# A change to a kernel

A Trainium2 kernel in raw Bass. Each change is traced through the code before it is run; then its result is given, and at the end why.

## The inputs

From the reference program:

~~~python
kernel_name = 'mk_seq_preln_d1_jaxref_r4_00af31'
~~~

The reference program's inputs, by name, type and shape:

~~~text
L0_attn_x: float32 [4, 2048, 256]
L0_attn_Wq: float32 [256, 256]
L0_attn_bq: float32 [256]
L0_attn_Wk: float32 [256, 256]
L0_attn_bk: float32 [256]
L0_attn_Wv: float32 [256, 256]
L0_attn_bv: float32 [256]
L0_attn_Wo: float32 [256, 256]
L0_attn_bo: float32 [256]
L0_ffn_W_r: float32 [256, 256]
L0_ffn_W_k: float32 [256, 256]
L0_ffn_W_v: float32 [256, 256]
L0_ffn_mu_r: float32 [256]
L0_ffn_mu_k: float32 [256]
~~~

## The kernel

This version passes the check below. Parts that the changes do not touch are left out, as marked.

~~~python
from contextlib import ExitStack
import concourse.bass as bass
from concourse import mybir
F32 = mybir.dt.float32
F16 = mybir.dt.float16
I32 = mybir.dt.int32
ALU = mybir.AluOpType
ACT = mybir.ActivationFunctionType
AX = mybir.AxisListType
P = 128
B, N, C, H = 4, 2048, 256, 16
D = C // H
KH = C // P
TB = 512
TT = TB // P
BLOCKS = B * N // TB
BPB = N // TB
G = 4
UNITS = B * H // G
QB = N // TB
ITS = UNITS * QB
CH = N // P
KB = N // TB
PARTS = 2
PAIRS = ((0, 0), (1, 0), (0, 1))
SR = len(PAIRS) * D
MR = SR + PARTS
HALF = P // 2
GP = G // 2
QRING = 4
OUTPUTS = 2 * G
STORES = 4 + 4
GAIN = 2.0 ** 8
SCALE = float(D) ** 0.5 / GAIN
SHIFT_UNIT = 2.0 ** 14
EPS = 1e-5
RSQRT_SEED = float(0x5F3759DF)
DMA = 16
class Steps:
    CREDIT = 2
    def __init__(self, sem, names):
        self.sem, self.names = sem, names
    def start(self, eng):
        eng.sem_inc(self.sem, self.CREDIT * len(self.names))
    def done(self, ins):
        ins.then_inc(self.sem, 1)
    def done_alone(self, eng):
        eng.sem_inc(self.sem, 1)
    def value(self, block, name):
        return (block + self.CREDIT) * len(self.names) + self.names.index(name) + 1
    def wait(self, eng, block, name):
        eng.wait_ge(self.sem, self.value(block, name))
LN_STEPS = ([f"stats{t}" for t in range(TT)] + ["all stats"] + [f"meanvar{t}" for t in range(TT)] +
            ["eps", "shift", "seed"] + [f"newton{n}{s}" for n in range(3) for s in "abc"] +
            [f"norm{t}" for t in range(TT)])
def settle(eng, sem):
    eng.sem_inc(sem, 1)
def layernorm(dve, steps, blk, x, xn, stats, mv, w, ready=None):
    ve, half, y, t, z = (w[:, n, :] for n in range(5))
# ... lines 60 to 78 left out
        steps.done(dve.scalar_tensor_tensor(out=z, in0=t, scalar=-0.5, in1=ve, op0=ALU.mult, op1=ALU.mult))
        steps.wait(dve, blk, f"newton{n}b")
        steps.done(dve.scalar_tensor_tensor(out=y, in0=z, scalar=1.5, in1=y, op0=ALU.add, op1=ALU.mult))
# ... lines 82 to 89 left out
    pool.affine_select(out=ident[:, :], in_=ident[:, :], compare_op=ALU.not_equal, fill=1.0, base=0,
                       pattern=[[-1, P]], channel_multiplier=1).then_inc(sem, 1)
class AttendInputs:
    K_INC, Q_INC, V_INC = DMA * len(PAIRS), DMA * len(PAIRS) * 2, DMA
    def __init__(self, ctx, nc, q_d, k_d, v_d):
        self.q_d, self.k_d, self.v_d = q_d, k_d, v_d
        self.ks = ctx.enter_context(nc.sbuf_tensor("a_ks", [P, 2, GP, N], F16))
        self.qs = ctx.enter_context(nc.sbuf_tensor("a_qs", [P, QRING, GP * TB], F16))
        self.v_in = ctx.enter_context(nc.sbuf_tensor("a_vin", [P, 2, CH, G * D], F32))
        self.s_k = ctx.enter_context(nc.semaphore("a_s_k"))
        self.s_q = ctx.enter_context(nc.semaphore("a_s_q"))
        self.s_v = ctx.enter_context(nc.semaphore("a_s_v"))
        self.s_unit = ctx.enter_context(nc.semaphore("a_s_unit"))
        self.s_wr = [ctx.enter_context(nc.semaphore(f"p_s_wr{s}")) for s in range(2)]
    def set_unit(self, pool):
        for par in range(2):
            pool.memset(self.ks[par * HALF + 32:par * HALF + 64, :, :, :], SHIFT_UNIT).then_inc(self.s_unit, 1)
            pool.wait_ge(self.s_unit, par + 1)
    def load_k(self, sp, piece):
        g = piece % G
        for r, (_, a) in enumerate(PAIRS):
            row = (g % 2) * HALF + r * D
            sp.dma_start(self.ks[row:row + D, (piece // G) % 2, g // 2, :],
                         self.k_d[piece // H, (piece // (H // KH)) % KH, a,
                                  bass.ds((piece % (H // KH)) * D, D), :]).then_inc(self.s_k, DMA)
    def load_q(self, sp, it):
        seq, grp, qb = it // (G * QB), (it // QB) % G, it % QB
        src = self.q_d[seq * QB + qb, grp // 2, :, bass.ds((grp % 2) * G * D, G * D), :].rearrange(
            "a (u e d) t -> a e d u t", e=2, d=D)
        for par in range(2):
            for r, (a, _) in enumerate(PAIRS):
                row = par * HALF + r * D
                sp.dma_start(self.qs[row:row + D, it % QRING, :].rearrange("p (u t) -> p u t", u=GP),
                             src[a, par]).then_inc(self.s_q, DMA)
    def load_v(self, sp, piece):
        c = (piece % G) * (CH // G)
        sp.dma_start(self.v_in[:, (piece // G) % 2, bass.ds(c, CH // G), :],
                     self.v_d[piece // G, :, bass.ds(c, CH // G), :]).then_inc(self.s_v, DMA)
    def first(self, sp, n):
        if n == 0:
            sp.wait_ge(self.s_unit, 2)
        else:
            sp.wait_ge(self.s_k, self.K_INC * n)
            sp.wait_ge(self.s_q, self.Q_INC * min(n, QRING - 1))
            sp.wait_ge(self.s_v, self.V_INC * n)
        self.load_k(sp, n)
        if n < QRING - 1:
            self.load_q(sp, n)
        self.load_v(sp, n)
class MixInputs:
    HH = H // KH
    N_IN = (HH + 2) * KH
    W = H * N // P
    NW = 4 + 3 + 1
    def __init__(self, ctx, nc, x, num_d, den_d, rden_d, bv, woT, bo, wrT, wkT, wvT, mu_r, mu_k):
        def sb(name, shape):
            return ctx.enter_context(nc.sbuf_tensor(name, shape, F32))
        def sem(name):
            return ctx.enter_context(nc.semaphore(name))
        def two(name, shape):
            return [sb(f"m_{name}{s}", shape) for s in range(2)]
        self.x_v = x.rearrange("b (m t p) c -> (b m) p t c", p=P, t=TT)
        self.num_d, self.den_d, self.rden_d = num_d, den_d, rden_d
        self.weights = {"o": woT, "r": wrT, "k": wkT, "v": wvT}
        self.columns = {"bv": bv, "mr": mu_r, "mk": mu_k}
        self.bo = bo
        self.w_sb = {n: sb(f"m_w{n}", [P, KH, C]) for n in "orkv"}
        self.col = {n: sb(f"m_{n}", [P, KH]) for n in ("bv", "mr", "mk")}
        self.bo_sb = sb("m_bo", [P, C])
        self.x_sb = two("x", [P, TT, C])
        self.num, self.rden, self.hT = (two(n, [P, KH, TB]) for n in ("num", "rden", "hT"))
        self.den, self.inv = sb("m_den", [P, B, self.W]), sb("m_inv", [P, B, self.W])
        self.o_sb = sb("a_o", [P, TB])
        self.s_w, self.s_gate, self.s_inv = sem("m_s_w"), sem("m_s_gate"), sem("m_s_inv")
        self.s_den, self.s_rden = ([sem(f"m_s_{n}{seq}") for seq in range(B)] for n in ("den", "rden"))
        self.s_in = [sem(f"m_s_in{s}") for s in range(2)]
        self.s_num = sem("a_s_out")
        self.ln = Steps(sem("m_s_ln"), ["x10", "x11"] + LN_STEPS)
        self.pf = Steps(sem("m_s_pf"), ["proj0", "proj"])
        self.gf = Steps(sem("m_s_gf"), ["h0", "h1", "xb"])
        self.af = Steps(sem("m_s_af"), ["bias0", "bias1"])
    def by_seq(self, t, seq):
        return t[seq].rearrange("h (a w) -> (h a) w", w=self.W)
# ... lines 173 to 213 left out
            self.gf.wait(ac, blk, f"h{k}")
            self.af.done(ac.activation(self.hT[n % 2][:, k, :], self.hT[n % 2][:, k, :], ACT.Identity,
                                       bias=self.col["bv"][:, k:k + 1]))
def stage_project(nc, psum, x, wqT, wkT, wvT, bq, bk, q_d, k_d, v_d, ahead):
    with ExitStack() as ctx:
        def sb(name, shape, dt):
            return ctx.enter_context(nc.sbuf_tensor(name, shape, dt))
        def sem(name):
            return ctx.enter_context(nc.semaphore(name))
# ... lines 223 to 225 left out
        scaled = sb("p_sb", [P, 2 * KH], F32)
# ... lines 227 to 233 left out
        xnT = [sb(f"p_xnT{s}", [P, KH, TB], F32) for s in range(2)]
        full = [sb(f"p_full{s}", [P, 4, TB], F32) for s in range(2)]
        parts = [sb(f"p_parts{s}", [P, 4, PARTS, TB], F16) for s in range(2)]
        v_sb = [sb(f"p_v{s}", [P, TT, C], F32) for s in range(2)]
        stats = sb("p_stats", [P, TT, 6], F32)
        mv = sb("p_mv", [P, TT, 2], F32)
        work = sb("p_work", [P, 5, TT], F32)
        s_w = sem("p_s_w")
        s_id = sem("p_s_id")
        s_sq, s_sum, s_gain = sem("p_s_sq"), sem("p_s_sum"), sem("p_s_gain")
        s_gate = sem("p_s_gate")
        s_x = [sem(f"p_s_x{s}") for s in range(2)]
        s_wr = ahead.s_wr
        jobs = [("q", 0), ("q", 1), ("k", 0), ("k", 1)]
        ln = Steps(sem("p_s_ln"), LN_STEPS)
        pe = Steps(sem("p_s_pe"), [f"{n}{h}" for n, h in jobs] + ["v0", "v1"])
        pt = Steps(sem("p_s_pt"), ["turned0", "turned1"])
        act = Steps(sem("p_s_act"), ["xnT0", "xnT1"])
        av = Steps(sem("p_s_av"), [f"{s}{n}{h}" for n, h in jobs for s in ("full_", "part0_")] + ["v0", "v1"])
        least = Steps(sem("p_s_least"), [f"part1_{n}{h}" for n, h in jobs])
        x_v = x.rearrange("b (m t p) c -> (b m) p t c", p=P, t=TT)
        block = ctx.enter_context(nc.Block())
        @block.sync
        def _(sp):
            def load(s, blk):
                sp.dma_start(x_sb[s][:, :, :], x_v[blk, :, :, :]).then_inc(s_x[s], DMA)
            def store(s, blk):
                av.wait(sp, blk, "v1")
                settle(sp, s_gate)
                seq, tb = blk // BPB, blk % BPB
                for n in range(4):
                    sp.dma_start(v_d[seq * 4 + n, :, bass.ds(tb * TT, TT), :],
                                 v_sb[s][:, :, n * G * D:(n + 1) * G * D]).then_inc(s_wr[s], DMA)
                for j, (n, h) in enumerate(jobs):
                    least.wait(sp, blk, f"part1_{n}{h}")
                    settle(sp, s_gate)
                    dst = (q_d[blk, h] if n == "q" else
                           k_d[seq, h, :, :, bass.ds(tb * TB, TB)])
                    sp.dma_start(dst.rearrange("a p t -> p a t"), parts[s][:, j, :, :]).then_inc(s_wr[s], DMA)
            for s in range(2):
                sp.sem_inc(s_wr[s], DMA)
                load(s, s)
            for n, src in (("q", wqT), ("k", wkT), ("v", wvT)):
                sp.dma_start(w_sb[n][:, :, :], src.rearrange("(k p) n -> p k n", p=P)).then_inc(s_w, DMA)
            for n, src in enumerate((bq, bk)):
                sp.dma_start(bias[:, n * KH:(n + 1) * KH], src).then_inc(s_w, DMA)
            with sp.Fori(0, BLOCKS // 2 - 1) as turn:
                for s in range(2):
                    blk = turn * 2 + s
                    ln.wait(sp, blk, f"norm{TT - 1}")
                    settle(sp, s_gate)
                    load(s, blk + 2)
                    store(s, blk)
            for s in range(2):
                blk = BLOCKS - 2 + s
                av.wait(sp, blk - 1, "v1")
                settle(sp, s_gate)
                ahead.first(sp, s)
                store(s, blk)
        @block.gpsimd
        def _(pool):
            least.start(pool)
            make_identity(pool, ident, s_id)
            pool.memset(ones[:, :], 1.0).then_inc(s_id, 1)
            pool.wait_ge(s_id, 3)
            ahead.set_unit(pool)
            with pool.Fori(0, BLOCKS // 2) as turn:
                for s in range(2):
                    for j, (n, h) in enumerate(jobs):
                        av.wait(pool, turn * 2 + s, f"part0_{n}{h}")
                        least.done(pool.tensor_tensor(parts[s][:, j, 1, :], full[s][:, j, :],
                                                      parts[s][:, j, 0, :], ALU.subtract))
        @block.vector
        def _(dve):
            ln.start(dve)
            def gains():
                square, r, e, u = (ratio[:, n, :] for n in range(4))
                dve.wait_ge(s_w, DMA * 5)
                dve.tensor_tensor(bound[:, :], bias[:, :], bias[:, :], ALU.mult).then_inc(s_gain, 1)
                dve.wait_ge(s_gain, 1)
                dve.wait_ge(s_sum, 1)
                dve.scalar_tensor_tensor(out=bound[:, :], in0=psum[:, 7, 0:2 * KH], scalar=float(C),
                                         in1=bound[:, :], op0=ALU.mult, op1=ALU.add).then_inc(s_gain, 1)
                dve.wait_ge(s_gain, 2)
                dve.tensor_scalar(bound[:, :], bound[:, :], 1e-30, 1e30, ALU.max, ALU.min).then_inc(s_gain, 1)
                dve.wait_ge(s_gain, 3)
                dve.reciprocal(square, bound[:, 0:KH]).then_inc(s_gain, 1)
                dve.wait_ge(s_gain, 4)
                dve.tensor_tensor(r, square, bound[:, KH:2 * KH], ALU.mult).then_inc(s_gain, 1)
                dve.wait_ge(s_gain, 5)
                dve.tensor_scalar(r, r, 1e-36, 1e36, ALU.max, ALU.min).then_inc(s_gain, 1)
                dve.wait_ge(s_gain, 6)
                dve.tensor_scalar(e.bitcast(I32), r.bitcast(I32), 23, None, ALU.logical_shift_right
                                  ).then_inc(s_gain, 1)
                dve.wait_ge(s_gain, 7)
                dve.tensor_scalar(u.bitcast(I32), e.bitcast(I32), 1.0, None, ALU.add).then_inc(s_gain, 1)
                dve.wait_ge(s_gain, 8)
                dve.tensor_scalar(e.bitcast(I32), u.bitcast(I32), 2, None, ALU.logical_shift_right
                                  ).then_inc(s_gain, 1)
                dve.wait_ge(s_gain, 9)
                dve.tensor_scalar(gain[:, 0:KH].bitcast(I32), e.bitcast(I32), 99.0, 2.0 ** 23, ALU.add, ALU.mult
                                  ).then_inc(s_gain, 1)
                dve.tensor_scalar(u.bitcast(I32), e.bitcast(I32), -1.0, 163.0, ALU.mult, ALU.add
                                  ).then_inc(s_gain, 1)
                dve.wait_ge(s_gain, 11)
                dve.tensor_scalar(gain[:, KH:2 * KH].bitcast(I32), u.bitcast(I32), 2.0 ** 23, None, ALU.mult
                                  ).then_inc(s_gain, 1)
                dve.wait_ge(s_gain, 12)
                dve.tensor_tensor(scaled[:, :], bias[:, :], gain[:, :], ALU.mult).then_inc(s_gain, 1)
            def norm(blk, s, turn):
                dve.wait_ge(s_x[s], DMA * (turn + 1))
                layernorm(dve, ln, blk, x_sb[s], xn[s], stats, mv, work)
            def pair(turn, last):
                for s in range(2):
                    blk = turn * 2 + s
                    if not (last and s):
                        norm(blk + 1, 1 - s, turn + s)
            norm(0, 0, 0)
            gains()
            with dve.Fori(0, BLOCKS // 2 - 1) as turn:
                pair(turn, False)
            pair(BLOCKS // 2 - 1, True)
# ... lines 356 to 409 left out
        def _(ac):
            act.start(ac)
            av.start(ac)
            ac.wait_ge(s_w, DMA * 5)
            for n in range(2):
                ac.activation(w_sq[:, n, :, :], w_sb["qk"[n]][:, :, :], ACT.Square).then_inc(s_sq, 1)
            def keep_turned(blk, s):
                for h in range(KH):
                    pt.wait(ac, blk, f"turned{h}")
                    act.done(ac.copy(xnT[s][:, h, :], psum[:, h, :]))
            def keep_v(blk, s, half):
                pe.wait(ac, blk, f"v{half}")
                av.done(ac.copy(v_sb[s][:, 2 * half:2 * half + 2, :].rearrange("p t c -> p (t c)"),
                                psum[:, 6 + half, :]))
            def pair(turn, last):
                for s in range(2):
                    blk = turn * 2 + s
                    ac.wait_ge(s_wr[s], DMA * (STORES * turn + 1))
                    for j, (n, h) in enumerate(jobs):
                        pe.wait(ac, blk, f"{n}{h}")
                        col = "qk".index(n) * KH + h
                        av.done(ac.activation(full[s][:, j, :], psum[:, 2 + j, :], ACT.Identity,
                                              bias=scaled[:, col:col + 1], scale=gain[:, col:col + 1]))
                        av.done(ac.activation(parts[s][:, j, 0, :], psum[:, 2 + j, :], ACT.Identity,
                                              bias=scaled[:, col:col + 1], scale=gain[:, col:col + 1]))
                    keep_v(blk, s, 0)
                    if not (last and s):
                        keep_turned(blk + 1, 1 - s)
                    keep_v(blk, s, 1)
            keep_turned(0, 0)
            ac.wait_ge(s_gain, 13)
            with ac.Fori(0, BLOCKS // 2 - 1) as turn:
                pair(turn, False)
            pair(BLOCKS // 2 - 1, True)
def stage_attend(nc, psum, num_d, den_d, inputs, ahead):
    AHEAD = 5
    LEAD = CH + AHEAD
    STEPS = ITS * CH
    ST, O, RING, NRING = 0, 4, 5, 3
    CHAIN = 4
    TURN_J, TURN_I = 2, 2
    with ExitStack() as ctx:
        def sb(name, shape, dt):
            return ctx.enter_context(nc.sbuf_tensor(name, shape, dt))
        def sem(name):
            return ctx.enter_context(nc.semaphore(name))
        ks, qs, v_in = inputs.ks, inputs.qs, inputs.v_in
        v_st = sb("a_vst", [P, CH, G, 32], F32)
        p_sb = sb("a_p", [P, 2, G, TB], F32)
        o_sb = ahead.o_sb
        ident = sb("a_ident", [P, P], F16)
        mx = sb("a_mx", [P, G * TT, KB], F32)
        m = sb("a_m", [P, G * TT], F32)
        m_parts = sb("a_mparts", [P, PARTS, G * TT], F16)
# ... lines 464 to 466 left out
        s_k, s_q, s_v = inputs.s_k, inputs.s_q, inputs.s_v
        s_vc = sem("a_s_vc")
        s_st = sem("a_s_st")
        s_exp = sem("a_s_exp")
        s_sp = sem("a_s_sp")
        s_mx = sem("a_s_mx")
        s_ch = sem("a_s_ch")
        s_mr = sem("a_s_mr")
        s_pv = sem("a_s_pv")
        s_oe = sem("a_s_oe")
        s_out = ahead.s_num
        K_INC, Q_INC, V_INC = inputs.K_INC, inputs.Q_INC, inputs.V_INC
        M_INC, OUT_INC = DMA * PARTS * 2, DMA * OUTPUTS
        def after(eng, sem, value):
            if value > 0:
                eng.wait_ge(sem, value)
        def turn_at(pit):
            return (pit + 1) * CH + TURN_J
        def slot(j, i):
            turns = (j - TURN_J + (i >= TURN_I)  - 1) // CH if j >= TURN_J else 0
            return 4 * j + i + max(turns, 0)
        def turn_slot(pit):
            return 4 * min(turn_at(pit), STEPS) + (TURN_I if pit + 1 < ITS else 0) + pit
        def bank(n):
            return RING + n % NRING
        def peak_of(j):
            pit, ps = j // CH, j % CH
            return pit, ps // 8, (ps // 2) % TT, ps % 2
        block = ctx.enter_context(nc.Block())
        @block.sync
        def _(sp):
            def rows(it):
                sp.wait_ge(s_mx, turn_slot(it) + 1)
                for a in range(PARTS):
                    for par in range(2):
                        row, src = par * HALF + SR + a, (a * 2 + par) * GP * TT
                        sp.dma_start(qs[row:row + 1, it % QRING, :].rearrange("o (n p) -> o n p", p=P),
                                     m_rows[src:src + GP * TT, :]).then_inc(s_mr, DMA)
            def out(it):
                sp.wait_ge(s_oe, it + 1)
                seq, grp, qb = it // (G * QB), (it // QB) % G, it % QB
                for g in range(G):
                    head, row = grp * G + g, 32 * g
                    sp.dma_start(num_d[bass.ds(head * D, D), bass.ds(seq * N + qb * TB, TB)],
                                 o_sb[row:row + D, :]).then_inc(s_out, DMA)
                    sp.dma_start(den_d[seq, bass.ds(head, 1), bass.ds(qb * TB, TB)],
                                 o_sb[row + D:row + D + 1, :]).then_inc(s_out, DMA)
            def body(it):
                sp.wait_ge(s_st, it * 2 * CH + 1)
                sp.wait_ge(s_vc, (it // QB) * CH + CH)
                if it + G < ITS:
                    inputs.load_k(sp, it + G)
                    inputs.load_v(sp, it + G)
                if it + QRING - 1 < ITS:
                    inputs.load_q(sp, it + QRING - 1)
                if it + 1 < ITS:
                    rows(it + 1)
                sp.wait_ge(s_k, K_INC * min(it + G + 1, ITS))
                sp.wait_ge(s_v, V_INC * min(it + G + 1, ITS))
                sp.wait_ge(s_q, Q_INC * min(it + QRING, ITS))
                out(it)
            sp.sem_inc(s_out, DMA)
            for n in range(2, G):
                inputs.first(sp, n)
            for s in range(2):
                sp.wait_ge(inputs.s_wr[s], DMA * (STORES * (BLOCKS // 2) + 1))
            rows(0)
            for it in range(ITS):
                if it == ITS - 2:
                    ahead.load_constants(sp)
                    for seq in range(B - 1):
                        ahead.load_sums(sp, seq)
                if it == ITS - 1:
                    for seq in range(B - 1):
                        ahead.store_inverse(sp, seq)
                    for n in range(2):
                        sp.wait_ge(ahead.s_rden[0], DMA)
                        ahead.load(sp, n, n)
                body(it)
        @block.gpsimd
        def _(pool):
            ahead.gf.start(pool)
            make_identity(pool, ident, s_id)
            pool.memset(v_st[:, :, :, :], 0.0).then_inc(s_one, 1)
            pool.wait_ge(s_one, 1)
            pool.memset(v_st[:, :, :, D:D + 1], 1.0).then_inc(s_one, 1)
            pool.wait_ge(s_one, 2)
            for u in range(UNITS):
                for c in range(CH):
                    if c % (CH // G) == 0:
                        pool.wait_ge(s_v, V_INC * (u * G + c // (CH // G) + 1))
                    after(pool, s_pv, (u * QB - 1) * CH + c + 1)
                    pool.tensor_copy(v_st[:, c, :, 0:D],
                                     v_in[:, u % 2, c, :].rearrange("p (g d) -> p g d", g=G)).then_inc(s_vc, 1)
            pool.wait_ge(ahead.s_w, DMA * ahead.NW)
            for n in range(2):
                ahead.heads(pool, n, n)
        @block.scalar
        def _(ac):
            ahead.af.start(ac)
            def exp(it, c):
                after(ac, s_pv, it * CH + c - 1)
                for half in range(2):
                    ac.wait_ge(s_st, it * 2 * CH + 2 * c + half + 1)
                    ac.activation(p_sb[:, c % 2, 2 * half:2 * half + 2, :],
                                  psum[:, ST + 2 * half:ST + 2 * half + 2, :], ACT.Exp,
                                  scale=SCALE).then_inc(s_exp, 1)
            def keep_output(it):
                ac.wait_ge(s_pv, it * CH + CH)
                ac.wait_ge(s_out, it * OUT_INC + DMA)
                ac.copy(o_sb[:, :], psum[:, O, :]).then_inc(s_oe, 1)
            for it in range(ITS):
                for c in range(CH):
                    exp(it, c)
                    if c == 0 and it:
                        keep_output(it - 1)
            ac.wait_ge(ahead.s_w, DMA * ahead.NW)
            ahead.add_bias(ac, 0, 0)
            keep_output(ITS - 1)
        @block.vector
        def _(dve):
            def chain(pit, k):
                if k == 0:
                    dve.wait_ge(s_mx, slot(pit * CH + CH - 1, 3) + 1)
                    ins = dve.tensor_reduce(m[:, :], mx[:, :, :], AX.X, ALU.max)
                elif k == 1:
                    dve.wait_ge(s_ch, pit * CHAIN + 1)
                    ins = dve.tensor_scalar(m[:, :], m[:, :], -1.0 / SHIFT_UNIT, None, ALU.mult)
                elif k == 2:
                    dve.wait_ge(s_ch, pit * CHAIN + 2)
                    ins = dve.tensor_copy(m_parts[:, 0, :], m[:, :])
                else:
                    dve.wait_ge(s_ch, pit * CHAIN + 3)
                    ins = dve.tensor_tensor(m_parts[:, 1, :], m[:, :], m_parts[:, 0, :], ALU.subtract)
                ins.then_inc(s_ch, 1)
            def keep_rows(pit):
                n = turn_slot(pit)
                dve.wait_ge(s_sp, n + 1)
                after(dve, s_mr, M_INC * pit)
                dve.tensor_copy(m_rows[:, :], psum[0:PARTS * G * TT, bank(n), 0:P // 2].bitcast(F16)
                                ).then_inc(s_mx, 1)
            ahead.ln.start(dve)
            for j in range(STEPS):
                pit, pair, t, half = peak_of(j)
                for i in range(4):
                    if pit and (j % CH, i) == (TURN_J, TURN_I):
                        keep_rows(pit - 1)
                    n = slot(j, i)
                    if pit and (j % CH, i) == (0, 0):
                        dve.wait_ge(s_ch, (pit - 1) * CHAIN + 1)
                    dve.wait_ge(s_sp, n + 1)
                    par, kb = i % 2, 2 * half + i // 2
                    dve.tensor_reduce(mx[:, (par * GP + pair) * TT + t, kb:kb + 1], psum[:, bank(n), :],
                                      AX.X, ALU.max).then_inc(s_mx, 1)
                    if pit and j % CH == 0 and i < CHAIN - 1:
                        chain(pit - 1, i + 1)
                if j % CH == CH - 1:
                    chain(pit, 0)
            for k in range(1, CHAIN):
                chain(ITS - 1, k)
            keep_rows(ITS - 1)
            for seq in range(B - 1):
                ahead.invert(dve, seq)
        @block.tensor
        def _(te):
            def scores(it, c, pair):
                after(te, s_exp, (it * CH + c - 1) * 2 + pair + 1)
                for par in range(2):
                    row = par * HALF
                    mm = te.matmul(psum[:, ST + 2 * pair + par, :],
                                   ks[row:row + MR, (it // QB) % 2, pair, c * P:(c + 1) * P],
                                   qs[row:row + MR, it % QRING, pair * TB:(pair + 1) * TB], start=True, stop=True)
                mm.then_inc(s_st, 1)
            def peaks(j, i):
                pit, pair, t, half = peak_of(j)
                kb, at = 2 * half + i // 2, pair * TB + t * P
                if pit and (j % CH, i) == (TURN_J, TURN_I):
                    turn(pit - 1)
                after(te, s_mx, slot(j, i + 1) + 1 - NRING)
                for par in range(2):
                    row = par * HALF
                    te.matmul(psum[:, bank(slot(j, i + par)), :], qs[row:row + SR, pit % QRING, at:at + P],
                              ks[row:row + SR, (pit // QB) % 2, pair, kb * TB:(kb + 1) * TB],
                              start=True, stop=True).then_inc(s_sp, 1)
            def turn(pit):
                n = turn_slot(pit)
                te.wait_ge(s_ch, CHAIN * (pit + 1))
                te.wait_ge(s_mx, n + 1 - NRING)
                te.transpose(psum[0:PARTS * G * TT, bank(n), 0:P // 2].bitcast(F16),
                             m_parts[:, :, :].rearrange("p a n -> p (a n)"), ident[:, :]).then_inc(s_sp, 1)
            def loaded(j):
                pit, ps = j // CH, j % CH
                if ps == 0:
                    te.wait_ge(s_q, Q_INC * (pit + 1))
                if pit % QB == 0 and ps in (0, 8):
                    te.wait_ge(s_k, K_INC * (pit + (2 if ps == 0 else 4)))
            def times_v(it, c):
                te.wait_ge(s_exp, (it * CH + c) * 2 + 2)
                te.wait_ge(s_vc, (it // QB) * CH + c + 1)
                if c == 0:
                    after(te, s_oe, it)
                for g in range(G):
                    mm = te.matmul(psum[32 * g:32 * g + 32, O, :], v_st[:, c, g, :],
                                   p_sb[:, c % 2, g, :], start=(c == 0), stop=(c == CH - 1))
                mm.then_inc(s_pv, 1)
            ahead.pf.start(te)
            te.wait_ge(s_id, 2)
# ... lines 674 to 677 left out
            for n in range(STEPS):
                it, c, j = n // CH, n % CH, n + LEAD
                if c == 0:
                    te.wait_ge(s_mr, M_INC * (it + 1))
                scores(it, c, 0)
                if j < STEPS:
                    loaded(j)
                    peaks(j, 0)
                scores(it, c, 1)
                if n:
                    times_v((n - 1) // CH, (n - 1) % CH)
                if j < STEPS:
                    peaks(j, 2)
                if j == turn_at(ITS - 1):
                    turn(ITS - 1)
            times_v(ITS - 1, CH - 1)
def stage_mix(nc, psum, inputs, out):
    with ExitStack() as ctx:
        def sb(name, shape, dt):
            return ctx.enter_context(nc.sbuf_tensor(name, shape, dt))
        def sem(name):
            return ctx.enter_context(nc.semaphore(name))
# ... lines 700 to 714 left out
        s_id, s_gate = sem("m_s_id"), inputs.s_gate
# ... lines 716 to 720 left out
        at = Steps(sem("m_s_at"), ["xT0", "xT1"])
# ... lines 722 to 734 left out
        def uses(blk):
            return blk // 2
        @block.sync
        def _(sp):
            def back(blk, n):
                gb.wait(sp, blk, "y")
                settle(sp, s_gate)
                sp.dma_start(out_v[blk, :, :, :], y[n % 2][:, :, :]).then_inc(s_out[n % 2], DMA)
            for s in range(2):
                sp.sem_inc(s_out[s], DMA)
            def turn(blk, n):
                if there(blk + 3):
                    inputs.load(sp, blk + 3, n + 3)
                back(blk, n)
            sp.wait_ge(inputs.s_num, DMA * (OUTPUTS * ITS + 1))
            inputs.load_sums(sp, B - 1)
            for seq in range(1, B - 1):
                sp.wait_ge(inputs.s_rden[seq], DMA)
            inputs.load(sp, 2, 2)
            inputs.store_inverse(sp, B - 1)
            sp.wait_ge(inputs.s_rden[B - 1], DMA)
            turns(sp, turn)
            for s in range(2):
                sp.wait_ge(s_out[s], DMA * (BLOCKS // 2 + 1))
        @block.gpsimd
        def _(pool):
            gb.start(pool)
            make_identity(pool, ident, s_id)
            def turn(blk, n):
                s = n % 2
                ab.wait(pool, blk, "relu")
                pb_.wait(pool, blk - 1, "v")
                gb.done(pool.tensor_tensor(ka[:, :, :], kr[:, :, :], kr[:, :, :], ALU.mult))
                if there(blk + 2):
                    inputs.heads(pool, blk + 2, n + 2)
                vy.wait(pool, blk, "gated")
                gb.done(pool.tensor_tensor(y[s][:, :, :], y[s][:, :, :], x1[n % BPB][:, :, :], ALU.add))
            turns(pool, turn)
        @block.scalar
        def _(ac):
            for steps in (at, ab):
                steps.start(ac)
            def keep_turned(blk, n):
                for k in range(KH):
                    pf_t.wait(ac, blk, f"turned{k}")
                    vb.wait(ac, blk - 1, "prev")
                    at.done(ac.copy(xT[n % 2][:, k, 1:TB + 1], psum[:, 2 + k, :]))
            def turn(blk, n):
                s = n % 2
                pb_.wait(ac, blk, "k")
                gb.wait(ac, blk - 1, "sq")
                ab.done(ac.activation(kr[:, :, :], psum[:, 4:6, :], ACT.Relu))
                pb_.wait(ac, blk, "r")
                vy.wait(ac, blk - 2, "gated")
                ab.done(ac.activation(gate[s][:, :, :].rearrange("p t c -> p (t c)"),
                                      psum[:, 6:8, :].rearrange("p a c -> p (a c)"), ACT.Sigmoid))
                if there(blk + 1):
                    keep_turned(blk + 1, n + 1)
                if there(blk + 2):
                    inputs.add_bias(ac, blk + 2, n + 2)
            inputs.add_bias(ac, 1, 1)
            keep_turned(0, 0)
            turns(ac, turn)
        @block.vector
        def _(dve):
            for steps in (vb, vy):
                steps.start(dve)
            def front(blk, n):
                s = n % 2
                gf.wait(dve, blk, "xb")
                if n:
                    gb.wait(dve, blk - 3, "y")
                pf_t.wait(dve, blk - 1, "turned1")
                for b in range(2):
                    pf.wait(dve, blk, ("proj0", "proj")[b])
                    ln.done(dve.tensor_tensor(x1[n % BPB][:, 2 * b:2 * b + 2, :].rearrange("p t c -> p (t c)"),
                                              psum[:, b, :],
                                              x_sb[s][:, 2 * b:2 * b + 2, :].rearrange("p t c -> p (t c)"),
                                              ALU.add))
                layernorm(dve, ln, blk, x1[n % BPB], xn, stats, mv, work, ready=["x10", "x10", "x11", "x11"])
                at.wait(dve, blk, "xT1")
                if n % BPB == 0:
                    vb.done(dve.memset(xT[s][:, :, 0:1], 0.0))
                else:
                    vb.done(dve.tensor_copy(xT[s][:, :, 0:1], xT[1 - s][:, :, TB:TB + 1]))
                vb.wait(dve, blk, "prev")
                vb.done(dve.tensor_tensor(diff[:, :, :], xT[s][:, :, 1:TB + 1], xT[s][:, :, 0:TB],
                                          ALU.subtract))
                vb.wait(dve, blk, "diff")
                pb_.wait(dve, blk - 2, "r")
                for name, dst, mu in (("xk", xk, "mk"), ("xr", xr, "mr")):
                    for k in range(KH):
                        vb.done(dve.scalar_tensor_tensor(out=dst[s][:, k, :], in0=diff[:, k, :],
                                                         scalar=col[mu][:, k:k + 1], in1=xT[s][:, k, 0:TB],
                                                         op0=ALU.mult, op1=ALU.add))
            def back(blk, n):
                s = n % 2
                pb_.wait(dve, blk, "v")
                ab.wait(dve, blk, "gate")
                dve.wait_ge(s_out[s], DMA * (uses(blk) + 1))
                vy.done(dve.tensor_tensor(y[s][:, :, :].rearrange("p t c -> p (t c)"),
                                          psum[:, 4:6, :].rearrange("p a c -> p (a c)"),
                                          gate[s][:, :, :].rearrange("p t c -> p (t c)"), ALU.mult))
            def turn(blk, n):
                if there(blk + 1):
                    front(blk + 1, n + 1)
                back(blk, n)
            front(0, 0)
            inputs.invert(dve, B - 1)
            turns(dve, turn)
# ... lines 845 to 885 left out
            def turn(blk, n):
                if there(blk + 1):
                    proj(blk + 1, n + 1)
                products(blk, n)
                if there(blk + 1):
                    turned(blk + 1, n + 1)
                value(blk, n)
# ... lines 893 to 896 left out
def build(nc, a):
    dram = nc.dram_tensor
    q_d = dram("q_parts", (BLOCKS, KH, PARTS, P, TB), F16).ap()
    k_d = dram("k_parts", (B, KH, PARTS, P, N), F16).ap()
    v_d = dram("v_rows", (UNITS, P, CH, G * D), F32).ap()
    num_d = dram("numerators", (C, B * N), F32).ap()
    den_d = dram("denominators", (B, H, N), F32).ap()
    rden_d = dram("inverse_denominators", (B, H, N), F32).ap()
    with ExitStack() as ctx:
        psum = ctx.enter_context(nc.psum_tensor("psum", [P, 8, TB], F32))
        attend_inputs = AttendInputs(ctx, nc, q_d, k_d, v_d)
        mix_inputs = MixInputs(ctx, nc, a["x"], num_d, den_d, rden_d, a["bv"], a["woT"], a["bo"], a["fwrT"],
                               a["fwkT"], a["fwvT"], a["mu_r"], a["mu_k"])
        stage_project(nc, psum, a["x"], a["wqT"], a["wkT"], a["wvT"], a["bq"], a["bk"], q_d, k_d, v_d,
                      attend_inputs)
        stage_attend(nc, psum, num_d, den_d, attend_inputs, mix_inputs)
        stage_mix(nc, psum, mix_inputs, a["out"])
def kernel(L0_attn_x, L0_attn_Wq, L0_attn_bq, L0_attn_Wk, L0_attn_bk, L0_attn_Wv, L0_attn_bv,
# ... lines 915 to 925 left out
    a = {n: nc.dram_tensor(n, w.shape, mybir.dt.from_np(w.dtype), kind="ExternalInput").ap()
         for n, w in arrays.items()}
    a["out"] = nc.dram_tensor("out", (B, N, C), F32, kind="ExternalOutput").ap()
# ... lines 929 to 931 left out
~~~

## The check

Each version is built for the chip and then run in the instruction-level simulator with its race detector on. The run must end, and the outputs must be finite and agree with the reference within bounds. A version can fail by a data race, a semaphore race, a deadlock, NaN or inf, wrong values, a read of memory that it has not written, or a refusal by the build. The simulator fills memory that was never written with NaN and refuses most reads of bytes that still belong to an earlier tile.

## Change 1, to the kernel above

~~~diff
--- before.py
+++ after.py
@@ -29,10 +29,11 @@
 GP = G // 2
 QRING = 4
 OUTPUTS = 2 * G
-STORES = 4 + 4
+STORES = 4 + 4 + 2
 GAIN = 2.0 ** 8
 SCALE = float(D) ** 0.5 / GAIN
 SHIFT_UNIT = 2.0 ** 14
+LEAST = -3.0e38
 EPS = 1e-5
 RSQRT_SEED = float(0x5F3759DF)
 DMA = 16
@@ -90,9 +91,10 @@
     pool.affine_select(out=ident[:, :], in_=ident[:, :], compare_op=ALU.not_equal, fill=1.0, base=0,
                        pattern=[[-1, P]], channel_multiplier=1).then_inc(sem, 1)
 class AttendInputs:
-    K_INC, Q_INC, V_INC = DMA * len(PAIRS), DMA * len(PAIRS) * 2, DMA
-    def __init__(self, ctx, nc, q_d, k_d, v_d):
-        self.q_d, self.k_d, self.v_d = q_d, k_d, v_d
+    K_INC, Q_INC, V_INC = DMA * len(PAIRS) * 2, DMA * len(PAIRS) * 2, DMA
+    def __init__(self, ctx, nc, q_d, k_d, kd_d, v_d):
+        self.q_d, self.k_d, self.kd_d, self.v_d = q_d, k_d, kd_d, v_d
+        self.kd = ctx.enter_context(nc.sbuf_tensor("a_kd", [P, 2, GP, TB], F16))
         self.ks = ctx.enter_context(nc.sbuf_tensor("a_ks", [P, 2, GP, N], F16))
         self.qs = ctx.enter_context(nc.sbuf_tensor("a_qs", [P, QRING, GP * TB], F16))
         self.v_in = ctx.enter_context(nc.sbuf_tensor("a_vin", [P, 2, CH, G * D], F32))
@@ -112,6 +114,9 @@
             sp.dma_start(self.ks[row:row + D, (piece // G) % 2, g // 2, :],
                          self.k_d[piece // H, (piece // (H // KH)) % KH, a,
                                   bass.ds((piece % (H // KH)) * D, D), :]).then_inc(self.s_k, DMA)
+            sp.dma_start(self.kd[row:row + D, (piece // G) % 2, g // 2, :],
+                         self.kd_d[piece // H, (piece // (H // KH)) % KH, a,
+                                   bass.ds((piece % (H // KH)) * D, D), TB:2 * TB]).then_inc(self.s_k, DMA)
     def load_q(self, sp, it):
         seq, grp, qb = it // (G * QB), (it // QB) % G, it % QB
         src = self.q_d[seq * QB + qb, grp // 2, :, bass.ds((grp % 2) * G * D, G * D), :].rearrange(
@@ -214,7 +219,7 @@
             self.gf.wait(ac, blk, f"h{k}")
             self.af.done(ac.activation(self.hT[n % 2][:, k, :], self.hT[n % 2][:, k, :], ACT.Identity,
                                        bias=self.col["bv"][:, k:k + 1]))
-def stage_project(nc, psum, x, wqT, wkT, wvT, bq, bk, q_d, k_d, v_d, ahead):
+def stage_project(nc, psum, x, wqT, wkT, wvT, bq, bk, q_d, k_d, kd_d, v_d, ahead):
     with ExitStack() as ctx:
         def sb(name, shape, dt):
             return ctx.enter_context(nc.sbuf_tensor(name, shape, dt))
@@ -234,6 +239,8 @@
         xnT = [sb(f"p_xnT{s}", [P, KH, TB], F32) for s in range(2)]
         full = [sb(f"p_full{s}", [P, 4, TB], F32) for s in range(2)]
         parts = [sb(f"p_parts{s}", [P, 4, PARTS, TB], F16) for s in range(2)]
+        apart = sb("p_apart", [P, TB // 2], F32)
+        kd_parts = [sb(f"p_kd{s}", [P, KH, PARTS, TB // 2], F16) for s in range(2)]
         v_sb = [sb(f"p_v{s}", [P, TT, C], F32) for s in range(2)]
         stats = sb("p_stats", [P, TT, 6], F32)
         mv = sb("p_mv", [P, TT, 2], F32)
@@ -241,7 +248,7 @@
         s_w = sem("p_s_w")
         s_id = sem("p_s_id")
         s_sq, s_sum, s_gain = sem("p_s_sq"), sem("p_s_sum"), sem("p_s_gain")
-        s_gate = sem("p_s_gate")
+        s_gate, s_settled = sem("p_s_gate"), sem("p_s_settled")
         s_x = [sem(f"p_s_x{s}") for s in range(2)]
         s_wr = ahead.s_wr
         jobs = [("q", 0), ("q", 1), ("k", 0), ("k", 1)]
@@ -250,7 +257,8 @@
         pt = Steps(sem("p_s_pt"), ["turned0", "turned1"])
         act = Steps(sem("p_s_act"), ["xnT0", "xnT1"])
         av = Steps(sem("p_s_av"), [f"{s}{n}{h}" for n, h in jobs for s in ("full_", "part0_")] + ["v0", "v1"])
-        least = Steps(sem("p_s_least"), [f"part1_{n}{h}" for n, h in jobs])
+        least = Steps(sem("p_s_least"), [f"part1_{n}{h}" for n, h in jobs] +
+                      [f"{s}_kd{h}" for h in range(KH) for s in ("apart", "part0", "part1")])
         x_v = x.rearrange("b (m t p) c -> (b m) p t c", p=P, t=TT)
         block = ctx.enter_context(nc.Block())
         @block.sync
@@ -270,6 +278,11 @@
                     dst = (q_d[blk, h] if n == "q" else
                            k_d[seq, h, :, :, bass.ds(tb * TB, TB)])
                     sp.dma_start(dst.rearrange("a p t -> p a t"), parts[s][:, j, :, :]).then_inc(s_wr[s], DMA)
+                for h in range(KH):
+                    least.wait(sp, blk, f"part1_kd{h}")
+                    settle(sp, s_gate)
+                    dst = kd_d[seq, h, :, :, bass.ds(tb * (TB // 2), TB // 2)]
+                    sp.dma_start(dst.rearrange("a p t -> p a t"), kd_parts[s][:, h, :, :]).then_inc(s_wr[s], DMA)
             for s in range(2):
                 sp.sem_inc(s_wr[s], DMA)
                 load(s, s)
@@ -303,6 +316,16 @@
                         av.wait(pool, turn * 2 + s, f"part0_{n}{h}")
                         least.done(pool.tensor_tensor(parts[s][:, j, 1, :], full[s][:, j, :],
                                                       parts[s][:, j, 0, :], ALU.subtract))
+                    for h in range(KH):
+                        least.wait(pool, turn * 2 + s, f"part1_k{KH - 1}" if h == 0 else "part1_kd0")
+                        k = full[s][:, KH + h, :]
+                        least.done(pool.tensor_tensor(apart[:, :], k[:, 0:TB // 2], k[:, TB // 2:TB], ALU.subtract))
+                        least.wait(pool, turn * 2 + s, f"apart_kd{h}")
+                        settle(pool, s_settled)
+                        least.done(pool.tensor_copy(kd_parts[s][:, h, 0, :], apart[:, :]))
+                        least.wait(pool, turn * 2 + s, f"part0_kd{h}")
+                        least.done(pool.tensor_tensor(kd_parts[s][:, h, 1, :], apart[:, :], kd_parts[s][:, h, 0, :],
+                                                      ALU.subtract))
         @block.vector
         def _(dve):
             ln.start(dve)
@@ -447,16 +470,19 @@
     STEPS = ITS * CH
     ST, O, RING, NRING = 0, 4, 5, 3
     CHAIN = 4
+    COPY = 4
     TURN_J, TURN_I = 2, 2
     with ExitStack() as ctx:
         def sb(name, shape, dt):
             return ctx.enter_context(nc.sbuf_tensor(name, shape, dt))
         def sem(name):
             return ctx.enter_context(nc.semaphore(name))
-        ks, qs, v_in = inputs.ks, inputs.qs, inputs.v_in
+        ks, kd, qs, v_in = inputs.ks, inputs.kd, inputs.qs, inputs.v_in
         v_st = sb("a_vst", [P, CH, G, 32], F32)
         p_sb = sb("a_p", [P, 2, G, TB], F32)
         o_sb = ahead.o_sb
+        copied = sb("a_copied", [P, 2, TB], F32)
+        larger = sb("a_larger", [P, TB], F32)
         ident = sb("a_ident", [P, P], F16)
         mx = sb("a_mx", [P, G * TT, KB], F32)
         m = sb("a_m", [P, G * TT], F32)
@@ -473,6 +499,7 @@
         s_ch = sem("a_s_ch")
         s_mr = sem("a_s_mr")
         s_pv = sem("a_s_pv")
+        s_lg, s_rs = sem("a_s_lg"), sem("a_s_rs")
         s_oe = sem("a_s_oe")
         s_out = ahead.s_num
         K_INC, Q_INC, V_INC = inputs.K_INC, inputs.Q_INC, inputs.V_INC
@@ -482,11 +509,21 @@
                 eng.wait_ge(sem, value)
         def turn_at(pit):
             return (pit + 1) * CH + TURN_J
+        def copies(j):
+            return max(-(-(j - LEAD) // COPY), 0)
+        def is_copied(j):
+            return copies(j + 1) > copies(j)
         def slot(j, i):
-            turns = (j - TURN_J + (i >= TURN_I)  - 1) // CH if j >= TURN_J else 0
-            return 4 * j + i + max(turns, 0)
+            turns = max((j - TURN_J + (i >= TURN_I) - 1) // CH, 0)
+            return 4 * j + i - 2 * copies(j) - 2 * is_copied(j) * (i >= 2) + turns
         def turn_slot(pit):
-            return 4 * min(turn_at(pit), STEPS) + (TURN_I if pit + 1 < ITS else 0) + pit
+            return slot(STEPS - 1, 3) + 1 if pit + 1 == ITS else slot(turn_at(pit), TURN_I) - 1
+        def unit(n, pair):
+            return 2 * n + pair + min(copies(n + LEAD + 1), copies(STEPS))
+        def copy_unit(j):
+            return unit(j - LEAD, 0) - 1
+        def pair_of_banks(u):
+            return ST + 2 * (u % 2)
         def bank(n):
             return RING + n % NRING
         def peak_of(j):
@@ -512,7 +549,7 @@
                     sp.dma_start(den_d[seq, bass.ds(head, 1), bass.ds(qb * TB, TB)],
                                  o_sb[row + D:row + D + 1, :]).then_inc(s_out, DMA)
             def body(it):
-                sp.wait_ge(s_st, it * 2 * CH + 1)
+                sp.wait_ge(s_st, unit(it * CH, 0) + 1)
                 sp.wait_ge(s_vc, (it // QB) * CH + CH)
                 if it + G < ITS:
                     inputs.load_k(sp, it + G)
@@ -567,16 +604,26 @@
             def exp(it, c):
                 after(ac, s_pv, it * CH + c - 1)
                 for half in range(2):
-                    ac.wait_ge(s_st, it * 2 * CH + 2 * c + half + 1)
-                    ac.activation(p_sb[:, c % 2, 2 * half:2 * half + 2, :],
-                                  psum[:, ST + 2 * half:ST + 2 * half + 2, :], ACT.Exp,
+                    u = unit(it * CH + c, half)
+                    at = pair_of_banks(u)
+                    ac.wait_ge(s_st, u + 1)
+                    ac.activation(p_sb[:, c % 2, 2 * half:2 * half + 2, :], psum[:, at:at + 2, :], ACT.Exp,
                                   scale=SCALE).then_inc(s_exp, 1)
+            def copy(j):
+                u = copy_unit(j)
+                at = pair_of_banks(u)
+                ac.wait_ge(s_st, u + 1)
+                after(ac, s_lg, 2 * copies(j))
+                ac.activation(copied[:, :, :], psum[:, at:at + 2, :], ACT.Relu).then_inc(s_exp, 1)
             def keep_output(it):
                 ac.wait_ge(s_pv, it * CH + CH)
                 ac.wait_ge(s_out, it * OUT_INC + DMA)
                 ac.copy(o_sb[:, :], psum[:, O, :]).then_inc(s_oe, 1)
             for it in range(ITS):
                 for c in range(CH):
+                    j = it * CH + c + LEAD
+                    if j < STEPS and is_copied(j):
+                        copy(j)
                     exp(it, c)
                     if c == 0 and it:
                         keep_output(it - 1)
@@ -611,17 +658,31 @@
                 for i in range(4):
                     if pit and (j % CH, i) == (TURN_J, TURN_I):
                         keep_rows(pit - 1)
-                    n = slot(j, i)
                     if pit and (j % CH, i) == (0, 0):
                         dve.wait_ge(s_ch, (pit - 1) * CHAIN + 1)
-                    dve.wait_ge(s_sp, n + 1)
                     par, kb = i % 2, 2 * half + i // 2
-                    dve.tensor_reduce(mx[:, (par * GP + pair) * TT + t, kb:kb + 1], psum[:, bank(n), :],
-                                      AX.X, ALU.max).then_inc(s_mx, 1)
+                    q = (par * GP + pair) * TT + t
+                    n = slot(j, i)
+                    if not is_copied(j):
+                        dve.wait_ge(s_sp, n + 1)
+                        dve.tensor_reduce(mx[:, q, kb:kb + 1], psum[:, bank(n), :], AX.X, ALU.max).then_inc(s_mx, 1)
+                    elif i >= 2:
+                        dve.wait_ge(s_exp, copy_unit(j) + 1)
+                        dve.wait_ge(s_sp, n + 1)
+                        after(dve, s_lg, 2 * copies(j) + par)
+                        dve.tensor_tensor_reduce(out=larger[:, :], in0=psum[:, bank(n), :], in1=copied[:, par, :],
+                                                 scale=1.0, scalar=LEAST, op0=ALU.add, op1=ALU.max,
+                                                 accum_out=mx[:, q, kb - 1:kb]).then_inc(s_mx, 1)
+                        dve.wait_ge(s_mx, n + 1)
+                        dve.sem_inc(s_lg, 1)
                     if pit and j % CH == 0 and i < CHAIN - 1:
                         chain(pit - 1, i + 1)
                 if j % CH == CH - 1:
                     chain(pit, 0)
+                    if pit * CH < LEAD:
+                        dve.wait_ge(s_ch, pit * CHAIN + 1)
+                        dve.memset(mx[:, 0:G * TT:2, KB - 1:KB], LEAST).then_inc(s_rs, 1)
+                        dve.wait_ge(s_rs, pit + 1)
             for k in range(1, CHAIN):
                 chain(ITS - 1, k)
             keep_rows(ITS - 1)
@@ -630,10 +691,11 @@
         @block.tensor
         def _(te):
             def scores(it, c, pair):
-                after(te, s_exp, (it * CH + c - 1) * 2 + pair + 1)
+                u = unit(it * CH + c, pair)
+                after(te, s_exp, u - 1)
                 for par in range(2):
                     row = par * HALF
-                    mm = te.matmul(psum[:, ST + 2 * pair + par, :],
+                    mm = te.matmul(psum[:, pair_of_banks(u) + par, :],
                                    ks[row:row + MR, (it // QB) % 2, pair, c * P:(c + 1) * P],
                                    qs[row:row + MR, it % QRING, pair * TB:(pair + 1) * TB], start=True, stop=True)
                 mm.then_inc(s_st, 1)
@@ -642,11 +704,24 @@
                 kb, at = 2 * half + i // 2, pair * TB + t * P
                 if pit and (j % CH, i) == (TURN_J, TURN_I):
                     turn(pit - 1)
+                if is_copied(j) and i == 0:
+                    u = copy_unit(j)
+                    after(te, s_exp, u - 1)
+                    for par in range(2):
+                        row = par * HALF
+                        mm = te.matmul(psum[:, pair_of_banks(u) + par, :], qs[row:row + SR, pit % QRING, at:at + P],
+                                       kd[row:row + SR, (pit // QB) % 2, pair, :], start=True, stop=True)
+                    mm.then_inc(s_st, 1)
+                    return
                 after(te, s_mx, slot(j, i + 1) + 1 - NRING)
                 for par in range(2):
                     row = par * HALF
-                    te.matmul(psum[:, bank(slot(j, i + par)), :], qs[row:row + SR, pit % QRING, at:at + P],
-                              ks[row:row + SR, (pit // QB) % 2, pair, kb * TB:(kb + 1) * TB],
+                    keys = ks[row:row + SR, (pit // QB) % 2, pair, :]
+                    if is_copied(j):
+                        keys = keys.rearrange("p (b e t) -> p b e t", b=KB, e=2)[:, 2:4, 1, :]
+                    else:
+                        keys = keys[:, kb * TB:(kb + 1) * TB]
+                    te.matmul(psum[:, bank(slot(j, i + par)), :], qs[row:row + SR, pit % QRING, at:at + P], keys,
                               start=True, stop=True).then_inc(s_sp, 1)
             def turn(pit):
                 n = turn_slot(pit)
@@ -661,7 +736,7 @@
                 if pit % QB == 0 and ps in (0, 8):
                     te.wait_ge(s_k, K_INC * (pit + (2 if ps == 0 else 4)))
             def times_v(it, c):
-                te.wait_ge(s_exp, (it * CH + c) * 2 + 2)
+                te.wait_ge(s_exp, unit(it * CH + c, 1) + 1)
                 te.wait_ge(s_vc, (it // QB) * CH + c + 1)
                 if c == 0:
                     after(te, s_oe, it)
@@ -679,15 +754,15 @@
                 it, c, j = n // CH, n % CH, n + LEAD
                 if c == 0:
                     te.wait_ge(s_mr, M_INC * (it + 1))
-                scores(it, c, 0)
                 if j < STEPS:
                     loaded(j)
                     peaks(j, 0)
+                scores(it, c, 0)
                 scores(it, c, 1)
+                if j < STEPS:
+                    peaks(j, 2)
                 if n:
                     times_v((n - 1) // CH, (n - 1) % CH)
-                if j < STEPS:
-                    peaks(j, 2)
                 if j == turn_at(ITS - 1):
                     turn(ITS - 1)
             times_v(ITS - 1, CH - 1)
@@ -898,16 +973,17 @@
     dram = nc.dram_tensor
     q_d = dram("q_parts", (BLOCKS, KH, PARTS, P, TB), F16).ap()
     k_d = dram("k_parts", (B, KH, PARTS, P, N), F16).ap()
+    kd_d = dram("k_difference_parts", (B, KH, PARTS, P, N // 2), F16).ap()
     v_d = dram("v_rows", (UNITS, P, CH, G * D), F32).ap()
     num_d = dram("numerators", (C, B * N), F32).ap()
     den_d = dram("denominators", (B, H, N), F32).ap()
     rden_d = dram("inverse_denominators", (B, H, N), F32).ap()
     with ExitStack() as ctx:
         psum = ctx.enter_context(nc.psum_tensor("psum", [P, 8, TB], F32))
-        attend_inputs = AttendInputs(ctx, nc, q_d, k_d, v_d)
+        attend_inputs = AttendInputs(ctx, nc, q_d, k_d, kd_d, v_d)
         mix_inputs = MixInputs(ctx, nc, a["x"], num_d, den_d, rden_d, a["bv"], a["woT"], a["bo"], a["fwrT"],
                                a["fwkT"], a["fwvT"], a["mu_r"], a["mu_k"])
-        stage_project(nc, psum, a["x"], a["wqT"], a["wkT"], a["wvT"], a["bq"], a["bk"], q_d, k_d, v_d,
+        stage_project(nc, psum, a["x"], a["wqT"], a["wkT"], a["wvT"], a["bq"], a["bk"], q_d, k_d, kd_d, v_d,
                       attend_inputs)
         stage_attend(nc, psum, num_d, den_d, attend_inputs, mix_inputs)
         stage_mix(nc, psum, mix_inputs, a["out"])
~~~

### Trace

1. The hunks in order.
   - `STORES` goes from 8 to 10, and `LEAST` is added.
   - `K_INC` goes from 48 to 96. New SBUF `a_kd` [P,2,2,512] fp16. `load_k` adds three DMAs from `kd_d` columns 512:1024.
   - Stage project: new `apart` and `kd_parts`, six more `least` steps, two more stores per block, and Pool work with `s_settled`.
   - Attend names: `copied`, `larger`, `s_lg`, `s_rs`, `copies`, `is_copied`, `slot`, `turn_slot`, `unit`, `copy_unit`, `pair_of_banks`.
   - SP `body` waits by `unit`. ACT gains `copy(j)` with Relu. DVE gains `tensor_tensor_reduce`, `memset` and `sem_inc`.
   - PE: new bank and wait indices, a `kd` matmul, strided keys; `peaks(j, 0)` moves before the scores, and `times_v` after `peaks(j, 2)`.
   - `build` adds `kd_d` [B,KH,2,P,1024] fp16.

2. Project, Pool order. Issue order is `part1_q0,q1,k0,k1`, then `apart,part0,part1` for kd0 and kd1, which is the order of the names. With 10 names, credit is 20, and block 0 `part1_k1` is 24, `apart_kd0` is 25. Does one `apart` buffer suffice? h=1 waits for `part1_kd0`. The next block's h=0 waits for its own `part1_k1`, a value above the previous `part1_kd1`. All readers are done. `full[s][:, KH+h]` is job 2 or 3, covered by the earlier `av` waits.

3. Store counts. Per block: 4 V + 4 jobs + 2 kd = 10. ACT waits for `16*(10*turn+1)`; SP starts the semaphore at 16 and adds 160 per turn, so turn 1 needs 176 and gets 176. Can `full` or `kd_parts` be overwritten early? The last store follows `part1_kd1`, after every Pool read of `full[s]`. Pool's next `kd_parts[s]` write follows ACT's `part0` steps, which follow that wait. Attend waits for 16*(10*8+1)=1296, the whole total.

4. Are `kd_d` rows landed when `ahead.first(sp, 0)` reads them? SP waits for block 13's `v1`. ACT reached that only after `s_wr[1]` for turn 6, and before that `s_wr[0]` for turn 6. Blocks 0 to 11 are stored, and piece 0 needs blocks 0 to 3. Attend's columns 512:1024 come from blocks 2 and 3, at `tb*256`. Six DMAs per piece match 96. The printed `first` and `body` wait for each piece before the next, so no later DMA fills an earlier count.

5. Arithmetic. `kd` is first half minus second half of each 512-key block. Copied steps j = 21, 25, ... are 1 mod 4, so `half`=1: blocks 2 and 3. The keys view `[:,2:4,1,:]` picks the second halves of blocks 2 and 3, 512 columns in the same order. Relu(q·kd)+q·k_b equals the larger of the two. Contraction rows 0 to 47 match the three `load_k` row groups at each parity, so no unwritten `kd` row is read.

6. Does column 3 of `mx` keep a stale maximum? Copied steps write `kb-1` = 2 only, for t = 0 and 2. After pit 0 the memset covers even q, column 3. In pit 1, j=17 is uncopied and writes columns 2 and 3; j=21 finds LEAST. The memset after pit 1 resets column 3 again, and j=33 onward is copied. The memset waits for the chain's reduce, and DVE waits on `s_rs` before continuing.

7. Slots. slot(18,2)=72+2+1=75, turn_slot(0)=74. slot(20,3)=84; copied j=21 gives i=2: 84+2-2+1=85, i=3: 86; slot(22,0)=88-2+1=87. Contiguous. At the end copies(1023)=251, slot(1023,3)=4092+3-502+63=3656 and the last turn is 3657. Turns fall at j = 2 mod 4, never on a copied step. PE waits `slot(j,i+1)-2`, so both reused banks have been reduced.

8. Units. copy_unit(21)=0, unit(0,0)=1, unit(0,1)=2, unit(1,0)=3. At n=4: copy_unit(25)=9, unit(4,0)=10, while unit(3,1)=8. The cap copies(1024)=251 covers j up to 1021. PE waits `s_exp >= u-1`, the drain of unit u-2 in the same pair of banks. ACT issues copy, half 0, half 1, the same order as PE. `times_v` waits for unit(.,1)+1. Banks are 0-3 for units, 4 for O, 5-7 for the ring, disjoint.

9. `copied` and `larger`. ACT at j=25 waits `s_lg` 2, both reads of j=21 done. DVE increments `s_lg` only after `wait_ge(s_mx, n+1)`, so the sequencer increment follows a completed engine instruction. The second reduce at j=21 waits for 1 before overwriting `larger`.

10. Can the new order deadlock? At n=16, PE issues the copy of j=37, scores, then `peaks(37,2)`, which needs only earlier reduces, then `times_v` for n=15. ACT runs copy, two exps, then `keep_output(0)`, which needs that `times_v`. ACT's copy precedes `keep_output`, and its preceding exp(15) needs `times_v` of 12, issued at n=13. At n=17 `peaks(38,0)` needs slot(37,2), hence the copy, already free to run. `rows(1)` needs turn(1) at j=34, n=13, before PE's `s_mr` wait at n=16. At the tail turn(63) comes at n=1005, after the last peaks at n=1002. No cycle. The prologue (674-677) is left out; its j<21 steps are uncopied.

11. Overwrites of `kd`. `body(4)` loads piece 8 into slot 0 after `s_st` shows a score of n=64; unit 0 peaks ended at j=63. The Trainium skill states that matmuls complete in program order, so they are done.

12. Operands and space. `tensor_tensor_reduce` has one PSUM and one SBUF input, as the skill requires of VectorE. Pool touches SBUF only. Relu reads two banks and writes SBUF. Each matmul fills one bank. Is the keys operand, [48,2,256] against output [128,512], accepted? Both hold 512 columns with partitions from dim 0, and the access pattern is legal, but the builder's shape check is unseen. SBUF grows by 4096 bytes throughout, 5120 in project and 6144 in attend. A full total cannot be formed, but the printed tensors stay well below 208 KiB.

13. fp16 range and precision: the difference at most doubles k and is again split in two parts. The result only sets the softmax shift, common to numerator and denominator, so small error cancels.

14. No fault follows. The riskiest new access is DVE's read of `copied` beside its reuse by ACT, closed by `after(ac, s_lg, 2 * copies(j))` and `dve.wait_ge(s_exp, copy_unit(j) + 1)`. The remaining doubt is acceptance of the three-dimensional keys operand. The forecast is a pass.

Verdict before the run: it passes the check (chance of passing: 82 in 100).

### Result

The version passed the check.

## Why change 1 passed

A near version deadlocked:

~~~text
DeadlockException: Deadlock detected!
simulate(): machine quiescent with 38 timeline(s) still parked — deadlock:
  core 0 I-10125: parked on SemWait { wait: SyncWait { sync_type: semaphore, id: 143, ant_name: Some("a_s_exp"), wait_mode: sem_ge_imm, wait_value: Some(1), wait_reg: None }, receive_overhead_ns: 11 }
  core 0 I-1236: parked on SemWait { wait: SyncWait { sync_type: semaphore, id: 145, ant_name: Some("a_s_mx"), wait_mode: sem_ge_imm, wait_value: Some(132), wait_reg: None }, receive_overhead_ns: 0 }
[cut]
~~~

From that version to this one:

~~~diff
--- before.py
+++ after.py
@@ -472,5 +472,4 @@
     CHAIN = 4
     COPY = 4
-    RESETS = -(-LEAD // CH)
     TURN_J, TURN_I = 2, 2
     with ExitStack() as ctx:
@@ -501,5 +500,5 @@
         s_mr = sem("a_s_mr")
         s_pv = sem("a_s_pv")
-        s_lg = sem("a_s_lg")
+        s_lg, s_rs = sem("a_s_lg"), sem("a_s_rs")
         s_oe = sem("a_s_oe")
         s_out = ahead.s_num
@@ -615,5 +614,5 @@
                 at = pair_of_banks(u)
                 ac.wait_ge(s_st, u + 1)
-                ac.wait_ge(s_lg, 2 * copies(j) + RESETS)
+                after(ac, s_lg, 2 * copies(j))
                 ac.activation(copied[:, :, :], psum[:, at:at + 2, :], ACT.Relu).then_inc(s_exp, 1)
             def keep_output(it):
@@ -671,5 +670,5 @@
                         dve.wait_ge(s_exp, copy_unit(j) + 1)
                         dve.wait_ge(s_sp, n + 1)
-                        dve.wait_ge(s_lg, 2 * copies(j) + par + RESETS)
+                        after(dve, s_lg, 2 * copies(j) + par)
                         dve.tensor_tensor_reduce(out=larger[:, :], in0=psum[:, bank(n), :], in1=copied[:, par, :],
                                                  scale=1.0, scalar=LEAST, op0=ALU.add, op1=ALU.max,
@@ -683,6 +682,6 @@
                     if pit * CH < LEAD:
                         dve.wait_ge(s_ch, pit * CHAIN + 1)
-                        dve.memset(mx[:, 0:G * TT:2, KB - 1:KB], LEAST).then_inc(s_lg, 1)
-                        dve.wait_ge(s_lg, RESETS if pit else 1)
+                        dve.memset(mx[:, 0:G * TT:2, KB - 1:KB], LEAST).then_inc(s_rs, 1)
+                        dve.wait_ge(s_rs, pit + 1)
             for k in range(1, CHAIN):
                 chain(ITS - 1, k)
~~~

The first copied step, j=21, is the easiest place to break. ACT's `copy(21)` must run before DVE can reduce that step, and DVE reaches the second `memset` of `mx` only after j=31. The copy must therefore not wait for that reset.

In the passing version `copies(21)` is 0, so `after(ac, s_lg, 2 * copies(j))` issues no wait. The resets count on their own semaphore, `.then_inc(s_rs, 1)`, which only DVE waits on. `s_lg` counts only finished reads of `copied`.

The near version put both on `s_lg`. With `LEAD` 21 and `CH` 16, `RESETS` is 2, so `copy(21)` waited for `s_lg` 2. Only the reset after pit 0 had run, giving 1. The second sits behind DVE's j=21 wait for `copy_unit(21) + 1` = 1 on `a_s_exp`.

I-10125, parked on `a_s_exp` with wait value 1, is likely that DVE wait. I-1236 waits for `a_s_mx` 132, likely `rows(1)`: `turn_slot(1)` is 131. That is a consequence.

The deciding rule comes from the code: a wait may not need an increment that another engine issues only after a wait on what the waiter has yet to do. The message supports it, though ACT's wait is not in the printed part.

On a chip. No chip run of this version is shown, and a pass in the simulator leaves that open.

The trace in hindsight. The forecast was right. Steps 9 and 10 carried it, with the count of reads on `s_lg` and the search for cycles. Neither ran the first copy, j=21, where no wait on `s_lg` is issued, nor asked why the resets have their own semaphore.

Step 10 is false in "exp(15) needs `times_v` of 12, issued at n=13": the wait is for `s_pv` 14, so it needs `times_v` of 13, issued at n=14. The order still holds.

The result settles the doubt of step 12 over the three-dimensional keys operand: the build accepted it. Step 10 touched left-out lines of the kernel (the prologue, lines 674 to 677), and the run bears it out in the simulator.

To carry over. When a semaphore that frees a buffer also counts one-off resets, run the first use by hand and check that every increment in its threshold can happen before the waiter's partner blocks on that use.
